# A change to a kernel

A Trainium2 kernel in raw Bass. Each change is traced through the code before it is run; then its result is given, and at the end why.

## The inputs

The reference program's inputs, by name, type and shape:

~~~text
L0_attn_x: float32 [1, 2048, 512]
L0_attn_W_DQ: float32 [128, 512]
L0_attn_W_UQ: float32 [2048, 128]
L0_attn_W_QR: float32 [1024, 128]
L0_attn_W_DKV: float32 [128, 512]
L0_attn_W_UK: float32 [2048, 128]
L0_attn_W_UV: float32 [2048, 128]
L0_attn_W_KR: float32 [64, 512]
L0_attn_W_O: float32 [512, 2048]
L0_ffn_weight: float32 [512, 512]
L0_ffn_lora_A: float32 [8, 16, 512]
L0_ffn_lora_B: float32 [8, 512, 16]
L0_ffn_router_w: float32 [8, 512]
~~~

## The kernel

This version passes the check below. Parts that the changes do not touch are left out, as marked.

~~~python
from contextlib import ExitStack
import concourse.bass as bass
from concourse import mybir
from concourse.alu_op_type import AluOpType as ALU
ACT = mybir.ActivationFunctionType
AX = mybir.AxisListType
F32 = mybir.dt.float32
F32R = mybir.dt.float32r
P = 128
SEQ = 2048
DIM = 512
KC = DIM // P
TILES = SEQ // P
HEADS = 16
# ... lines 15 to 25 left out
GROUP = 4
GROUPS = TILES // GROUP
# ... lines 28 to 33 left out
C_KR = C_Q + LAT
C_ALL = C_KR + 2 * ROT
SMALL = C_Q - C_A
COUPLES = TILES // 2
CT = 2 * P
UNITS = 2 * COUPLES
UHEADS = HEADS // 2
HQ = UHEADS * CT
HW = HQ // 2
HH = UHEADS // 2
SK = 3 * P
SV = 2 * P
def since(eng, sem, count):
    if not isinstance(count, int) or count > 0:
        eng.wait_ge(sem, count)
def raw(ap):
    return ap.bitcast(F32)
class Persistent:
    def __init__(self, nc, ctx):
        def sb(name, shape, dt):
            return ctx.enter_context(nc.sbuf_tensor(name, shape, dt))
        self.cos = sb("cos", [P, SEQ + CT], F32)
        self.sin = sb("sin", [P, SEQ + CT], F32)
        self.absorb_h = sb("absorb_h", [P, HQ], F32R)
        self.absorb_l = sb("absorb_l", [P, HQ], F32R)
        self.qr_h = sb("qr_h", [P, 2 * GT], F32R)
        self.qr_l = sb("qr_l", [P, 2 * GT], F32R)
# ... lines 61 to 67 stand in the diff
            self.q_h, self.q_l, self.rot_hh, self.rot_l0 = (
                lent.enter_context(nc.sbuf_tensor(name, [P, HQ], F32R, side="right"))
                for name in ("q_h0", "q_l0", "rot_hh0", "rot_l0"))
            self.total = lent.enter_context(nc.sbuf_tensor("total0", [P, HQ], F32, side="right"))
        self.wo = ctx.enter_context(nc.sbuf_tensor("wo", [P, HEADS, DIM], F32, side="right"))
        self.uv = ctx.enter_context(nc.sbuf_tensor("uv", [P, HEADS, LAT], F32, side="right"))
def prepare(nc, keep, x, w_all, w_uq, w_uk, w_qr, lora_b, cos, sin, keys, values, linear, turned_out):
    ctx = ExitStack()
    with ctx:
        def sb(name, shape, dt=F32):
            return ctx.enter_context(nc.sbuf_tensor(name, shape, dt))
        def ps(name, shape):
            return ctx.enter_context(nc.psum_tensor(name, shape, F32))
        def sem(name):
            return ctx.enter_context(nc.semaphore(name))
        x_all = sb("x_all", [P, TILES, DIM])
        w_stage = sb("w_stage", [P, KC, C_ALL])
        w_h = sb("w_h", [P, KC, C_ALL], F32R)
        w_l = sb("w_l", [P, KC, C_ALL], F32R)
        xn = sb("xn", [P, GROUP, DIM])
        y = sb("y", [P, GROUP, DIM])
        qr_stage = sb("qr_stage", [P, 2 * GT])
        b_stage = sb("b_stage", [P, DIM])
        b_h = sb("b_h", [P, DIM], F32R)
        b_l = sb("b_l", [P, DIM], F32R)
        xt_h = sb("xt_h", [P, KC, GT], F32R)
        xt_l = sb("xt_l", [P, KC, GT], F32R)
        key_out = sb("key_out", [P, GROUP, SK], F32R)
        value_out = sb("value_out", [P, GROUP, SV], F32R)
        small = sb("small", [P, GROUP, ER + EXPERTS])
        turn_h = sb("turn_h", [P, GROUP, P], F32R)
        turn_l = sb("turn_l", [P, GROUP, P], F32R)
        weighted = sb("weighted", [P, GROUP, ER])
        rot_a = sb("rot_a", [P, GT])
        rot_b = sb("rot_b", [P, GT])
        ident = sb("ident", [P, P])
        prod = [w_stage[:, 0, n * 512:(n + 1) * 512] for n in range(2)] + [w_stage[:, 1, n * 512:(n + 1) * 512] for n in range(2)]
# ... lines 105 to 113 stand in the diff
        rt = [sb(f"rt{n}", [P, GROUP, EXPERTS]) for n in range(5)]
        rw = sb("rw", [P, GROUP, EXPERTS])
        base_ps = ps("base_ps", [P, GROUP, DIM])
        turn_ps = ps("turn_ps", [P, 2, 512])
        work_ps = ps("work_ps", [P, 2, 512])
        x_in, x_late = [sem(f"x_in{g}") for g in range(2)], sem("x_late")
        w_in = [sem(f"w_in{c}") for c in range(KC)]
        uqk_in, rest_in, qr_in = sem("uqk_in"), sem("rest_in"), sem("qr_in")
        constants = sem("constants")
        cleared = sem("cleared")
        absorbed = sem("absorbed")
        absorb_high = sem("absorb_high")
        absorb_split = sem("absorb_split")
        w_high, w_low = sem("w_high"), sem("w_low")
        rest_high, rest_low = sem("rest_high"), sem("rest_low")
        stats_done, var_done = sem("stats_done"), sem("var_done")
        dev_done, rstd_done = sem("dev_done"), sem("rstd_done")
        norm_done = sem("norm_done")
        turned = sem("turned")
        turn_high = sem("turn_high")
        turn_used = sem("turn_used")
        worked = sem("worked")
        work_high = sem("work_high")
        work_used = sem("work_used")
        based = sem("based")
        router_x = sem("router_x")
        router_e = sem("router_e")
# ... lines 141 to 160 left out
        def _(sp):
# ... lines 162 to 171 left out
            sp.dma_start(keep.cos[:, 0:SEQ], cos).then_inc(rest_in, 16)
            sp.dma_start(keep.sin[:, 0:SEQ], sin).then_inc(rest_in, 16)
# ... lines 174 to 178 left out
            def store_rows(g):
                sp.wait_ge(work_used, WORK * g + GROUP)
                sp.dma_start(values[bass.ds(g * GROUP, GROUP), :, :].rearrange("a p n -> p a n"),
                             raw(value_out[:, :, :])).then_inc(values_out, 16)
                sp.wait_ge(rope_s, ROPE * (g + 1))
                out = keys[bass.ds(g * GROUP, GROUP), :, :]
                sp.dma_start(out[:, :, 0:2 * P].rearrange("a p n -> p a n"),
                             raw(key_out[:, :, 0:2 * P])).then_inc(keys_out, 16)
                for n in range(4):
                    rows = out[:, (n // 2) * ROT:(n // 2 + 1) * ROT, 2 * P:SK].rearrange("a (f e) n -> e f a n", e=2)
                    sp.dma_start(rows[n % 2], raw(key_out[n * HALF:(n + 1) * HALF, :, 2 * P:SK])).then_inc(keys_out, 16)
            with sp.Fori(0, GROUPS - 1) as g:
                store_rows(g)
                sp.wait_ge(y_done, GROUP * (g + 1))
                sp.dma_start(linear[bass.ds(g * GROUP, GROUP), :, :].rearrange("a p n -> p a n"),
                             y[:, :, :]).then_inc(y_out, 16)
            store_rows(GROUPS - 1)
            for n in range(2):
                sp.wait_ge(r_step, 4 * n + 4)
                sp.dma_start(turned_out[n].rearrange("w p n -> p w n"),
                             raw(rot_hl[n]).rearrange("p w e n -> p w (e n)")).then_inc(turned_stored, 16)
            for a in range(GROUP):
                t = (GROUPS - 1) * GROUP + a
                sp.wait_ge(y_done, t + 1)
                sp.dma_start(linear[t], y[:, a, :]).then_inc(y_out, 16)
            sp.wait_ge(turned_stored, 32)
            sp.wait_ge(keys_out, 16 * KEY_STORES * GROUPS)
            sp.wait_ge(values_out, 16 * GROUPS)
            sp.wait_ge(y_out, 16 * (GROUPS - 1 + GROUP))
        @block.gpsimd
# ... lines 209 to 226 stand in the diff
            def absorb():
                pe.wait_ge(uqk_in, 32)
                for h in range(HEADS):
                    mm = pe.matmul(base_ps[:, h // 4, (h % 4) * P:(h % 4 + 1) * P], uq[:, h * P:(h + 1) * P],
                                   uk[:, h * P:(h + 1) * P], start=True, stop=True)
                    if h % 8 == 7:
                        mm.then_inc(absorbed, 1)
            pe.wait_ge(constants, CONSTANTS)
            def turn_x(a, ready, n):
                pe.wait_ge(norm_done, ready + a + 1)
                since(pe, turn_used, n + a - 1)
                for c in range(KC):
                    mm = pe.transpose(turn_ps[:, a % 2, c * P:(c + 1) * P], xn[:, a, c * P:(c + 1) * P], ident[:, :])
                mm.then_inc(turned, 1)
            for a in range(GROUP):
                turn_x(a, 0, 0)
            def rotary(n, banks):
                for m in range(4):
                    w, out = slice((4 * n + m) * P, (4 * n + m + 1) * P), banks[:, m // 2, (m % 2) * CT:(m % 2 + 1) * CT]
                    pe.matmul(out, keep.qr_h[:, w], keep.cq_h[:, 0:CT], start=True, stop=False)
                    pe.matmul(out, keep.qr_h[:, w], keep.cq_l[:, 0:CT], start=False, stop=False)
                    mm = pe.matmul(out, keep.qr_l[:, w], keep.cq_h[:, 0:CT], start=False, stop=True)
                mm.then_inc(r_scored, 1)
            def group(g, first=False, last=False):
                pe.wait_ge(turn_used, TURN * g + GROUP)
                for a in range(GROUP):
                    since(pe, work_used, WORK * g + (a - 1 if a else 0))
                    n = 0
                    for c in range(KC):
                        for xs, ws in ((xt_h, w_h), (xt_l, w_h), (xt_h, w_l)):
                            mm = pe.matmul(work_ps[:, a % 2, 0:SMALL], xs[:, c, a * P:(a + 1) * P],
                                           ws[:, c, C_A:C_Q], start=(n == 0), stop=(n == 3 * KC - 1))
                            n += 1
                    mm.then_inc(worked, 1)
                for k, col in enumerate((C_KV, C_Q, C_KR)):
                    pe.wait_ge(work_used, WORK * g + GROUP + k - 1)
                    n = 0
                    for c in range(KC):
                        for ws, xs in ((w_h, xt_h), (w_l, xt_h), (w_h, xt_l)):
                            mm = pe.matmul(work_ps[:, (GROUP + k) % 2, :], ws[:, c, col:col + P], xs[:, c, :],
                                           start=(n == 0), stop=(n == 3 * KC - 1))
                            n += 1
                    mm.then_inc(worked, 1)
# ... lines 270 to 276 left out
                for a in range(GROUP):
# ... lines 278 to 281 left out
                    for c in range(KC):
                        for xs, ws in ((xt_h, w_h), (xt_l, w_h), (xt_h, w_l)):
                            mm = pe.matmul(base_ps[:, a, :], xs[:, c, a * P:(a + 1) * P], ws[:, c, 0:DIM],
                                           start=(n == 0), stop=False)
                            n += 1
                mm.then_inc(based, 1)
                if not last:
                    for a in range(GROUP):
                        turn_x(a, GROUP * (g + 1), TURN * g + GROUP)
                pe.wait_ge(weighted_done, g + 1)
                if first:
                    pe.wait_ge(rest_low, 1)
                if last:
                    pe.wait_ge(r_read, 4)
                n0 = TURN * g + (GROUP if last else 2 * GROUP)
                for a in range(GROUP):
                    pe.wait_ge(turn_used, n0 + a - 1)
                    pe.transpose(turn_ps[:, a % 2, 0:P], weighted[:, a, :], ident[:, :]).then_inc(turned, 1)
                for a in range(GROUP):
                    pe.wait_ge(turn_used, n0 + a + 1)
                    pe.matmul(base_ps[:, a, :], turn_h[:, a, :], b_h[:, :], start=False, stop=False)
                    pe.matmul(base_ps[:, a, :], turn_l[:, a, :], b_h[:, :], start=False, stop=False)
                    pe.matmul(base_ps[:, a, :], turn_h[:, a, :], b_l[:, :], start=False,
                              stop=True).then_inc(linear_done, 1)
            pe.wait_ge(w_low, KC)
            group(0, first=True)
            with pe.Fori(1, GROUPS - 1) as g:
                group(g)
            group(GROUPS - 1, last=True)
        @block.scalar
        def _(act):
# ... lines 313 to 319 stand in the diff
            def turn_x(a, n):
                act.wait_ge(turned, n + a + 1)
                nc.scalar.copy(xt_h[:, :, a * P:(a + 1) * P],
                               turn_ps[:, a % 2, :].rearrange("p (c t) -> p c t", c=KC)).then_inc(turn_high, 1)
            for a in range(GROUP):
                turn_x(a, 0)
                act.wait_ge(w_in[a], 16)
                nc.scalar.copy(w_h[:, a, :], w_stage[:, a, :]).then_inc(w_high, 1)
            def group(g, first=False, last=False):
                since(act, values_out, 16 * g)
                for a in range(GROUP):
                    act.wait_ge(worked, WORK * g + a + 1)
                    nc.scalar.copy(value_out[:, a, 0:P], work_ps[:, a % 2, C_KV - C_A:SMALL]).then_inc(work_high, 1)
                act.wait_ge(router_x, g + 1)
                nc.scalar.activation(rt[1][:, :, :], rt[0][:, :, :], ACT.Exp).then_inc(router_e, 1)
                since(act, keys_out, 16 * KEY_STORES * g)
                act.wait_ge(worked, WORK * g + GROUP + 1)
                nc.scalar.copy(key_out[:, :, 0:P],
                               work_ps[:, 0, :].rearrange("p (a t) -> p a t", a=GROUP)).then_inc(work_high, 1)
                act.wait_ge(worked, WORK * g + GROUP + 2)
                nc.scalar.copy(keep.cq_h[:, bass.ds(g * GT, GT)], work_ps[:, 1, :]).then_inc(work_high, 1)
                if first:
                    for half in range(2):
                        act.wait_ge(absorbed, half + 1)
                        nc.scalar.copy(keep.absorb_h[:, half * HW:(half + 1) * HW],
                                       base_ps[:, 2 * half:2 * half + 2, :]).then_inc(absorb_high, 1)
                    act.wait_ge(rest_in, 48)
                    nc.scalar.copy(b_h[:, :], b_stage[:, :]).then_inc(rest_high, 1)
                    act.wait_ge(qr_in, 16)
                    nc.scalar.copy(keep.qr_h[:, :], qr_stage[:, :]).then_inc(rest_high, 1)
                if not last:
                    deviations(g + 1)
                if not last:
                    act.wait_ge(based, g + 1)
                    for a in range(GROUP):
                        turn_x(a, TURN * g + GROUP)
                n0 = TURN * g + (GROUP if last else 2 * GROUP)
                for a in range(GROUP):
                    act.wait_ge(turned, n0 + a + 1)
                    nc.scalar.copy(turn_h[:, a, :], turn_ps[:, a % 2, 0:P]).then_inc(turn_high, 1)
                since(act, y_out, 16 * g)
                for a in range(GROUP):
                    act.wait_ge(linear_done, GROUP * g + a + 1)
                    nc.scalar.copy(y[:, a, :], base_ps[:, a, :]).then_inc(y_done, 1)
            group(0, first=True)
            with act.Fori(1, GROUPS - 1) as g:
                group(g)
            group(GROUPS - 1, last=True)
        @block.vector
        def _(dve):
            def statistics(g):
                for a in range(GROUP):
                    t = bass.ds(g * GROUP + a, 1)
# ... lines 373 to 388 stand in the diff
                cols = slice(a * P, (a + 1) * P)
                nc.vector.tensor_tensor(xt_l[:, :, cols], turn_ps[:, a % 2, :].rearrange("p (c t) -> p c t", c=KC),
                                        xt_h[:, :, cols], ALU.subtract).then_inc(turn_used, 1)
            dve.wait_ge(x_in[0], 16)
            statistics(0)
            inverses(0)
            for a in range(GROUP):
                normalise(0, a)
            for a in range(GROUP):
                turn_x(a, 0)
                dve.wait_ge(w_high, a + 1)
                nc.vector.tensor_tensor(w_l[:, a, :], w_stage[:, a, :], w_h[:, a, :], ALU.subtract).then_inc(w_low, 1)
            dve.wait_ge(constants, CONSTANTS)
            def group(g, first=False, last=False):
                for a in range(GROUP):
                    dve.wait_ge(work_high, (WORK - 1) * g + a + 1)
                    nc.vector.tensor_copy(small[:, a, :], work_ps[:, a % 2, 0:ER + EXPERTS])
                    nc.vector.tensor_tensor(value_out[:, a, P:SV], work_ps[:, a % 2, C_KV - C_A:SMALL],
                                            value_out[:, a, 0:P], ALU.subtract).then_inc(work_used, 1)
                shape = [P, GROUP, EXPERTS]
                logits = small[:, :, ER:ER + EXPERTS]
                ranks = order[:, :].unsqueeze(1).to_broadcast(shape)
                most = r1[:, :].unsqueeze(2).to_broadcast(shape)
                expo, best, second, rest = rt[1:]
                step = [0]
                def then(ins):
                    step[0] += 1
                    ins.then_inc(router_s, 1)
# ... lines 417 to 435 left out
                then(nc.vector.reciprocal(r1[:, :], r1[:, :]))
# ... lines 437 to 449 left out
                nc.vector.tensor_tensor(keep.cq_l[:, bass.ds(g * GT, GT)], work_ps[:, 1, :],
                                        keep.cq_h[:, bass.ds(g * GT, GT)], ALU.subtract).then_inc(work_used, 1)
# ... lines 452 to 454 left out
                nc.vector.tensor_tensor(rot_a[0:ROT, :], work_ps[0:ROT, 0, :], keep.cos[0:ROT, bass.ds(g * GT, GT)],
                                        ALU.mult).then_inc(rope_s, 1)
                nc.vector.tensor_tensor(rot_b[0:ROT, :], work_ps[ROT:P, 0, :], keep.sin[ROT:P, bass.ds(g * GT, GT)],
# ... lines 458 to 469 left out
                if first:
                    for half in range(2):
                        dve.wait_ge(absorb_high, half + 1)
                        cols = slice(half * HW, (half + 1) * HW)
                        nc.vector.tensor_tensor(keep.absorb_l[:, cols], base_ps[:, 2 * half:2 * half + 2, :].rearrange("p b n -> p (b n)"),
                                                keep.absorb_h[:, cols], ALU.subtract).then_inc(absorb_split, 1)
# ... lines 476 to 478 left out
                    nc.vector.tensor_tensor(keep.qr_l[:, :], qr_stage[:, :], keep.qr_h[:, :], ALU.subtract).then_inc(rest_low, 1)
# ... lines 480 to 497 left out
            def turn_queries(n, banks):
                dve.wait_ge(r_scored, n + 1)
                cos, sin = (w[:, 0:CT].unsqueeze(1).to_broadcast([P, 2, CT]) for w in (keep.cos, keep.sin))
# ... lines 501 to 518 left out
        self.couple, self.par = couple, par
# ... lines 520 to 525 left out
def sweep(eng, pair):
# ... lines 527 to 530 left out
        for par in range(2):
# ... lines 532 to 544 left out
    done, adds = eng.alloc_register("pairs_done"), eng.alloc_register("adds_done")
    eng.reg_mov(done, 12)
    eng.reg_mov(adds, 16)
    with eng.Fori(2, COUPLES - 1) as m:
        units(m, eng.snap(done, min_val=12, max_val=PAIRS), eng.snap(adds, min_val=16, max_val=2 * PAIRS), FULL)
        eng.reg_add(done, done, 4 * m + 4)
        eng.reg_add(adds, adds, 8 * m + 4)
    before = PAIRS - 4 * COUPLES
    units(COUPLES - 1, before, 2 * before - 2 * (UNITS - 2), FULL)
PAIRS = 2 * COUPLES * (COUPLES + 1)
EARLY = UNITS - 2
SPREADS = 3
def attend(nc, keep, top, keys, values, turned, w_uv, w_o, heads_out, sums_out, inverses):
    ctx = ExitStack()
    with ctx:
        def sb(name, shape, dt=F32):
            return ctx.enter_context(nc.sbuf_tensor(name, shape, dt))
        def sem(name):
            return ctx.enter_context(nc.semaphore(name))
        key_slot = [sb(f"key_slot{n}", [P, SK], F32R) for n in range(2)]
        value_slot = [sb(f"value_slot{n}", [P, SV], F32R) for n in range(2)]
        q_h = [top.q_h, sb("q_h1", [P, HQ], F32R)]
        q_l = [top.q_l, sb("q_l1", [P, HQ], F32R)]
        rot_hh = [top.rot_hh, sb("rot_hh1", [P, HQ], F32R)]
        rot_l0 = [top.rot_l0, sb("rot_l01", [P, HQ], F32R)]
        prob = [sb(f"prob{n}", [P, HW]) for n in range(2)]
        prob_h = [sb(f"prob_h{n}", [P, HW], F32R) for n in range(2)]
        prob_l = [sb(f"prob_l{n}", [P, HW], F32R) for n in range(2)]
        total = [top.total, sb("total1", [P, HQ])]
        head_rows = sb("head_rows", [P, HQ])
# ... lines 575 to 581 stand in the diff
        zeroed = sem("zeroed")
        keys_in, values_in = sem("keys_in"), sem("values_in")
        scored = sem("scored")
        exp_done = sem("exp_done")
        bounded = sem("bounded")
        clipped = sem("clipped")
        high_done = sem("high_done")
        begun = sem("begun")
        summed = sem("summed")
        split = sem("split")
        weighed = sem("weighed")
        out_read = sem("out_read")
        q_scored = sem("q_scored")
        q_high = sem("q_high")
        q_split = sem("q_split")
        r_scored = sem("r_scored")
        r_read = sem("r_read")
        r_step = sem("r_step")
        passed = sem("passed")
        scattered = sem("scattered")
        first_scattered = sem("first_scattered")
        summed_up = sem("summed_up")
        sums_read = sem("sums_read")
        weights_in = sem("weights_in")
        early_in, inverted, inverses_out = sem("early_in"), sem("inverted"), sem("inverses_out")
        heads_stored, sums_stored = sem("heads_stored"), sem("sums_stored")
        block = ctx.enter_context(nc.Block())
        def one_of(ap, n):
            return ap[bass.ds(n, 1), :, :].rearrange("a p n -> (a p) n")
        def gather(eng, n, par, signal):
            mine = turned[bass.ds(n, 1), :, :, :]
            for to, rows, part in ((rot_hh, 0, 0), (rot_hh, ROT, 0), (rot_l0, 0, 1)):
                eng.dma_start(raw(to[par][rows:rows + ROT, :]).rearrange("r (q n) -> r q n", q=4),
                               mine[:, part, :, :].rearrange("a (q f) (e n) -> (f e) (a q) n", q=4, e=2)).then_inc(signal, 16)
        @block.sync
        def _(sp):
            loads_before = sp.alloc_register("loads_before")
            def pair(t, unit, k, slot, kind, prev):
                loaded = 16 * t
                if not isinstance(t, int):
                    sp.reg_mov(loads_before, loaded)
                    loaded = sp.snap(loads_before, min_val=0, max_val=16 * PAIRS)
                since(sp, scored, 2 * (t - 1))
                since(sp, keys_in, loaded)
                sp.dma_start(raw(key_slot[slot][:, :]), one_of(keys, k)).then_inc(keys_in, 16)
                since(sp, weighed, 2 * (t - 1))
                since(sp, values_in, loaded)
                sp.dma_start(raw(value_slot[slot][:, :]), one_of(values, k)).then_inc(values_in, 16)
            sweep(sp, pair)
            sp.wait_ge(heads_stored, 16 * UNITS)
            sp.wait_ge(sums_stored, 16 * UNITS)
            sp.wait_ge(weights_in, 32)
            sp.wait_ge(inverses_out, 16)
        @block.gpsimd
        def _(pool):
            for n in range(2):
                nc.gpsimd.memset(raw(rot_l0[n][ROT:P, :]), 0.0).then_inc(zeroed, 1)
            def store(n):
# ... lines 640 to 646 stand in the diff
                if has_next:
                    since(pool, passed, 16 * n)
                    pool.wait_ge(q_scored, queries)
                    pool.reg_add(queries, queries, 2)
                    gather(pool, n + 1, 1 - par, scattered)
                if not first:
                    store(n - 1)
                if has_second:
                    pool.wait_ge(r_step, 4 * n + 4)
                    pool.dma_start(turned[bass.ds(n + 2, 1), :, :, :].rearrange("a w p n -> p (a w) n"),
                                   raw(rot_hl[:, :, :, :]).rearrange("p w e n -> p w (e n)")).then_inc(passed, 16)
            during(0, 0, first=True)
            during(1, 1)
            with pool.Fori(1, COUPLES - 1) as m:
                for par in range(2):
                    during(2 * m + par, par)
            during(UNITS - 2, 0, has_second=False)
            pool.wait_ge(sums_stored, 16 * EARLY)
            pool.dma_start(early_sums[:, :], sums_out[0:EARLY].rearrange("u h t -> (u h) t")).then_inc(early_in, 16)
            pool.wait_ge(scored, 2 * (PAIRS - 2 * COUPLES) + 1)
            pool.dma_start(top.wo[:, :, :], w_o).then_inc(weights_in, 16)
            during(UNITS - 1, 1, has_next=False, has_second=False)
            pool.wait_ge(summed_up, UNITS - 1)
            pool.dma_start(top.uv[:, :, :], w_uv.rearrange("p (h l) -> p h l", h=HEADS)).then_inc(weights_in, 16)
            pool.wait_ge(inverted, 1)
            pool.dma_start(inverses[0:EARLY].rearrange("u h t -> (u h) t"), early_sums[:, :]).then_inc(inverses_out, 16)
            store(UNITS - 1)
        @block.tensor
        def _(pe):
            def latent(couple, heads, half):
                tokens = bass.ds(couple * CT, CT)
                for h in range(HH):
                    head = heads * UHEADS + half * HH + h
                    w, out = slice(head * P, (head + 1) * P), score_ps[:, half, h * CT:(h + 1) * CT]
                    pe.matmul(out, keep.absorb_h[:, w], keep.cq_h[:, tokens], start=True, stop=False)
                    pe.matmul(out, keep.absorb_h[:, w], keep.cq_l[:, tokens], start=False, stop=False)
                    mm = pe.matmul(out, keep.absorb_l[:, w], keep.cq_h[:, tokens], start=False, stop=True)
                mm.then_inc(q_scored, 1)
            def rotary(couple, heads):
                tokens = bass.ds(couple * CT, CT)
                for n in range(4):
                    w = slice((4 * heads + n) * P, (4 * heads + n + 1) * P)
                    out = score_ps[:, n // 2, 512 + (n % 2) * CT:512 + (n % 2 + 1) * CT]
                    pe.matmul(out, keep.qr_h[:, w], keep.cq_h[:, tokens], start=True, stop=False)
# ... lines 691 to 700 stand in the diff
                def columns(buffer, c):
                    if kind == LATE:
                        heads = buffer[:, :].rearrange("p (h t) -> p h t", t=CT)
                        return heads[:, half * HH:(half + 1) * HH, P:CT]
                    return buffer[:, half * HW + c * 512:half * HW + (c + 1) * 512]
                for c in range(1 if kind == LATE else 2):
                    out = score_ps[:, half, c * 512:(c + 1) * 512]
                    pe.matmul(out, key_high, columns(q_h[par], c), start=True, stop=False)
                    pe.matmul(out, key_high, columns(q_l[par], c), start=False, stop=False)
                    pe.matmul(out, key_low, columns(q_h[par], c), start=False, stop=False)
                    pe.matmul(out, key_rot, columns(rot_hh[par], c), start=False, stop=False)
                    mm = pe.matmul(out, key_rot, columns(rot_l0[par], c), start=False, stop=True)
                mm.then_inc(scored, 1)
            def weigh(t, half, slot, kind, last):
                pe.wait_ge(split, 2 * t + half + 1)
                high, low = value_slot[slot][:, 0:P], value_slot[slot][:, P:SV]
                first = kind == CORNER
                for c in range(2):
                    out = out_ps[:, 2 * half + c, :]
                    cols = slice(c * 512, (c + 1) * 512)
                    p_h, p_l = prob_h[half][:, cols], prob_l[half][:, cols]
                    if kind == LATE:
                        out = out.rearrange("p (h t) -> p h t", t=CT)[:, :, P:CT]
                        cols = slice(c * 256, (c + 1) * 256)
                        p_h, p_l = (p[half][:, cols].rearrange("p (h t) -> p h t", t=P) for p in (prob_h, prob_l))
                    pe.matmul(out, high, p_h, start=first, stop=False)
                    pe.matmul(out, high, p_l, start=False, stop=False)
                    mm = pe.matmul(out, low, p_h, start=False, stop=last)
                mm.then_inc(weighed, 1)
            def pair(t, unit, k, slot, kind, prev):
# ... lines 731 to 736 left out
                    if prev == LATE:
                        since(pe, r_read, 4 * n)
                if kind == LATE and unit.has_next:
                    pe.wait_ge(q_split, 2 * n + 3)
                if kind == FULL and prev == LATE and unit.has_second:
                    pe.wait_ge(r_read, 4 * n + 4)
                since(pe, exp_done, 2 * t - 1)
                scores(0, par, slot, kind)
                if prev is not None:
                    pe.wait_ge(values_in, 16 * t)
                    if prev == CORNER:
                        since(pe, sums_read, n)
                    weigh(t - 1, 0, 1 - slot, prev, kind == CORNER)
                if kind == LATE and unit.has_next:
                    pe.wait_ge(q_split, 2 * n + 4)
                since(pe, exp_done, 2 * t)
                scores(1, par, slot, kind)
                if prev is not None:
                    if prev == CORNER:
                        since(pe, out_read, 2 * n)
                    weigh(t - 1, 1, 1 - slot, prev, kind == CORNER)
                if kind == CORNER:
                    if unit.has_next:
                        for half in range(2):
                            pe.wait_ge(exp_done, 2 * t + 1 + half)
                            latent(unit.next_couple, 1 - par, half)
# ... lines 763 to 769 stand in the diff
            latent(0, 0, 0)
            latent(0, 0, 1)
            pe.wait_ge(zeroed, 2)
            sweep(pe, pair)
            pe.wait_ge(values_in, 16 * PAIRS)
            for half in range(2):
# ... lines 776 to 782 stand in the diff
                act.wait_ge(q_scored, 2 * unit + half + 1)
                nc.scalar.copy(q_h[par][:, half * HW:(half + 1) * HW], score_ps[:, half, :]).then_inc(q_high, 1)
            def read_out(unit, half):
                if half == 0:
                    since(act, heads_stored, 16 * unit)
                nc.scalar.copy(head_rows[:, half * HW:(half + 1) * HW],
                               out_ps[:, 2 * half:2 * half + 2, :]).then_inc(out_read, 1)
# ... lines 790 to 796 stand in the diff
                def exponential(half):
                    act.wait_ge(scored, 2 * t + half + 1)
                    since(act, split, 2 * t + half - 1)
                    if kind == LATE:
                        act.wait_ge(begun, 2 * n + half + 1)
                    nc.scalar.activation(prob[half][:, 0:width], score_ps[:, half, 0:width], ACT.Exp,
                                         scale=QK_SCALE).then_inc(exp_done, 1)
                def high(half):
                    act.wait_ge(clipped, 2 * t + half + 1)
                    since(act, weighed, 2 * t + half - 1)
                    nc.scalar.copy(prob_h[half][:, 0:width], prob[half][:, 0:width]).then_inc(high_done, 1)
                def begin(half):
                    since(act, summed_up, n - 1)
                    act.wait_ge(clipped, 2 * t + half + 1)
                    nc.scalar.copy(total[par][:, half * HW:(half + 1) * HW], prob[half][:, :]).then_inc(begun, 1)
                if kind != CORNER:
                    for half in range(2):
                        exponential(half)
                        high(half)
                    return
                exponential(0)
                if prev is not None:
                    act.wait_ge(weighed, 2 * t - 1)
                    read_out(n - 1, 0)
                high(0)
                exponential(1)
                begin(0)
# ... lines 824 to 831 left out
                if prev is not None:
                    read_sums(n - 1, out_ps[:, 0, :])
# ... lines 834 to 840 left out
            read_sums(UNITS - 1, score_ps[:, 0, :])
        @block.vector
        def _(dve):
            def latent_low(unit, par, half):
                dve.wait_ge(q_high, 2 * unit + half + 1)
                cols = slice(half * HW, (half + 1) * HW)
                nc.vector.tensor_tensor(q_l[par][:, cols], score_ps[:, half, :], q_h[par][:, cols],
                                        ALU.subtract).then_inc(q_split, 1)
            def turn(n, couple):
                dve.wait_ge(r_scored, n + 1)
                tokens = bass.ds(couple * CT, CT)
                cos, sin = (w[:, tokens].unsqueeze(1).to_broadcast([P, 2, CT]) for w in (keep.cos, keep.sin))
                even, odd = (score_ps[:, eo, 512:1024].rearrange("p (g t) -> p g t", g=2) for eo in range(2))
# ... lines 854 to 866 left out
            def pair(t, unit, k, slot, kind, prev):
                n, par = unit.n, unit.par
                tokens = P if kind == LATE else CT
                for half in range(2):
# ... lines 871 to 875 left out
                    else:
# ... lines 877 to 879 left out
                        nc.vector.tensor_tensor(masked, masked, keep.causal[:, 0:P].unsqueeze(1).to_broadcast([P, HH, P]),
                                                ALU.mult).then_inc(clipped, 1)
                    if kind != CORNER:
                        sums = total[par][:, half * HW:(half + 1) * HW].rearrange("p (h t) -> p h t", t=CT)[:, :, CT - tokens:CT]
# ... lines 884 to 887 left out
                        nc.vector.tensor_tensor(sums, sums, p.rearrange("p (h t) -> p h t", t=tokens),
# ... lines 889 to 899 left out
                if kind == LATE and not unit.has_next:
                    dve.wait_ge(early_in, 16)
                    nc.vector.reciprocal(early_sums[:, :], early_sums[:, :]).then_inc(inverted, 1)
# ... lines 903 to 905 left out
def combine(nc, top, x, heads_in, sums_in, inverses, linear, out):
    ctx = ExitStack()
    with ctx:
        def sb(name, shape, dt=F32):
            return ctx.enter_context(nc.sbuf_tensor(name, shape, dt))
        def sem(name):
            return ctx.enter_context(nc.semaphore(name))
        FIRST = HEADS * 3 // 4
        late_sums = sb("late_sums", [(UNITS - EARLY) * UHEADS, CT])
# ... lines 915 to 925 left out
        sum_ps = ctx.enter_context(nc.psum_tensor("sum_ps", [P, 2, DIM], F32))
# ... lines 927 to 945 left out
        def tile_of(ap, t):
            return ap[bass.ds(t, 1), :, :].rearrange("a p n -> (a p) n")
# ... lines 948 to 950 left out
        def _(sp):
            def load_rows(t, par):
                since(sp, rows_split, 2 * (t - 1))
                tokens = slice(par * P, (par + 1) * P)
                for half in range(2):
                    unit, heads = bass.ds(t - par + half, 1), slice(half * UHEADS, (half + 1) * UHEADS)
                    sp.dma_start(rows[par][:, heads, :], heads_in[unit, :, :].rearrange(
                        "a p (h t) -> (a p) h t", t=CT)[:, :, tokens]).then_inc(rows_in[par], 16)
            def load_scale(t, par):
                tokens = slice(par * P, (par + 1) * P)
                for half in range(2):
                    unit, heads = bass.ds(t - par + half, 1), slice(half * UHEADS, (half + 1) * UHEADS)
                    sp.dma_start(scale[par][:, heads, :], inverses[unit, :, tokens].to_broadcast(
                        [P, UHEADS, P])).then_inc(scale_in[par], 16)
# ... lines 965 to 985 left out
            for par in range(2):
                store(TILES - 2 + par, par)
# ... lines 988 to 990 left out
        def _(pe):
# ... lines 992 to 995 left out
            def couple(n):
                for par in range(2):
                    t = 2 * n + par
                    since(pe, times[par], n)
                    for half in range(2):
                        pe.wait_ge(rows_split, 2 * t + half + 1)
                        for h in range(half * UHEADS, (half + 1) * UHEADS):
                            pe.matmul(sum_ps[:, par, :], rows_h[par][:, h, :], merged_h[:, h, :], start=(h == 0), stop=False)
                            pe.matmul(sum_ps[:, par, :], rows_h[par][:, h, :], merged_l[:, h, :], start=False, stop=False)
                            mm = pe.matmul(sum_ps[:, par, :], rows_l[par][:, h, :], merged_h[:, h, :],
                                           start=False, stop=(h == HEADS - 1))
                    mm.then_inc(projected[par], 1)
# ... lines 1008 to 1011 left out
        def _(act):
            def high_rows(t, par, n):
                since(act, projected[par], n)
                for half in range(2):
                    heads = slice(half * UHEADS, (half + 1) * UHEADS)
                    act.wait_ge(scaled, 2 * t + half + 1)
                    nc.scalar.copy(rows_h[par][:, heads, :], rows[par][:, heads, :]).then_inc(rows_high, 1)
# ... lines 1019 to 1022 left out
            for h in range(HEADS):
# ... lines 1024 to 1026 left out
                nc.scalar.copy(merged_h[:, h, :], merge_ps[:, h % 4, :]).then_inc(merge_high, 1)
# ... lines 1028 to 1035 left out
        def _(dve):
            def scale_rows(t, par, n):
                dve.wait_ge(rows_in[par], 32 * (n + 1))
                dve.wait_ge(scale_in[par], 32 * (n + 1))
                for half in range(2):
                    heads = slice(half * UHEADS, (half + 1) * UHEADS)
                    nc.vector.tensor_tensor(rows[par][:, heads, :], rows[par][:, heads, :], scale[par][:, heads, :],
                                            ALU.mult).then_inc(scaled, 1)
                for half in range(2):
                    heads = slice(half * UHEADS, (half + 1) * UHEADS)
# ... lines 1046 to 1065 left out
            for h in range(HEADS):
                if h == FIRST:
                    scale_rows(0, 0, 0)
                    dve.wait_ge(sums_loaded, 16)
                    nc.vector.reciprocal(late_sums[:, :], late_sums[:, :]).then_inc(inverted, 1)
# ... lines 1071 to 1077 left out
            scale_rows(TILES - 1, 1, COUPLES - 1)
            gates(TILES - 1, 1)
            finish(TILES - 2, 0, COUPLES - 1)
            finish(TILES - 1, 1, COUPLES - 1)
def program(nc, x, w_all, w_uq, w_uk, w_qr, lora_b, w_uv, w_o, cos, sin, out):
    keys = nc.dram_tensor("keys", [TILES, P, SK], F32, kind="Internal").ap()
    values = nc.dram_tensor("values", [TILES, P, SV], F32, kind="Internal").ap()
    linear = nc.dram_tensor("linear", [TILES, P, DIM], F32, kind="Internal").ap()
    heads_rows = nc.dram_tensor("heads_rows", [UNITS, P, HQ], F32, kind="Internal").ap()
    sums = nc.dram_tensor("sums_rows", [UNITS, UHEADS, CT], F32, kind="Internal").ap()
    inverses = nc.dram_tensor("inverses", [UNITS, UHEADS, CT], F32, kind="Internal").ap()
    turned = nc.dram_tensor("turned", [UNITS, 2, P, 1024], F32, kind="Internal").ap()
    with ExitStack() as ctx:
        with ExitStack() as first_phases:
            keep = Persistent(nc, first_phases)
            prepare(nc, keep, x, w_all, w_uq, w_uk, w_qr, lora_b, cos, sin, keys, values, linear, turned)
            top = Top(nc, ctx)
            attend(nc, keep, top, keys, values, turned, w_uv, w_o, heads_rows, sums, inverses)
        combine(nc, top, x, heads_rows, sums, inverses, linear, out)
# ... lines 1097 to 1126 left out
~~~

## The check

Each version is built for the chip and then run in the instruction-level simulator with its race detector on. The run must end, and the outputs must be finite and agree with the reference within bounds. A version can fail by a data race, a semaphore race, a deadlock, NaN or inf, wrong values, a read of memory that it has not written, or a refusal by the build. The simulator fills memory that was never written with NaN and refuses most reads of bytes that still belong to an earlier tile.

## Change 1, to the kernel above

~~~diff
--- before.py
+++ after.py
@@ -61,7 +61,7 @@
         self.cq_h = sb("cq_h", [P, SEQ + CT], F32R)
         self.cq_l = sb("cq_l", [P, SEQ + CT], F32R)
         self.causal = sb("causal", [P, CT], F32)
-        self.strip = sb("strip", [P, 2 * UHEADS - 1], F32)
+        self.ones = sb("ones", [P, 32], F32)
 class Top:
     def __init__(self, nc, ctx):
         with ExitStack() as lent:
@@ -105,9 +105,9 @@
         rot_f = w_stage[:, 2, 0:1024].rearrange("p (e n) -> p e n", e=2)
         rot_hl = [x_all[:, 4 * n:4 * n + 4, :].bitcast(F32R).rearrange("p (w e) n -> p w e n", w=2) for n in range(2)]
         stats = sb("stats", [P, GROUP, 6])
-        moments = sb("moments", [P, TILES, 2])
+        moments = sb("moments", [P, GROUP, 2])
         deviation = sb("deviation", [P, GROUP])
-        rstd = sb("rstd", [P, TILES])
+        rstd = sb("rstd", [P, GROUP])
         eps = sb("eps", [P, 1])
         order = sb("order", [P, EXPERTS])
         r1 = sb("r1", [P, GROUP])
@@ -209,18 +209,17 @@
         def _(pool):
             nc.gpsimd.memset(ident[:, :], 0.0).then_inc(cleared, 1)
             nc.gpsimd.memset(keep.causal[:, :], 1.0).then_inc(cleared, 1)
-            nc.gpsimd.memset(keep.strip[:, :], 0.0).then_inc(cleared, 1)
             nc.gpsimd.memset(eps[:, :], EPS).then_inc(constants, 1)
             for e in range(EXPERTS):
                 nc.gpsimd.memset(order[:, e:e + 1], float(EXPERTS - e)).then_inc(constants, 1)
             for t in (keep.cos, keep.sin, raw(keep.cq_h[:, :]), raw(keep.cq_l[:, :])):
                 nc.gpsimd.memset(t[:, SEQ:SEQ + CT], 0.0).then_inc(constants, 1)
-            pool.wait_ge(cleared, 3)
+            pool.wait_ge(cleared, 2)
             nc.gpsimd.affine_select(out=ident[:, :], in_=ident[:, :], compare_op=ALU.not_equal, fill=1.0,
                                     base=0, pattern=[[-1, P]], channel_multiplier=1).then_inc(constants, 1)
             nc.gpsimd.affine_select(out=keep.causal[:, :], in_=keep.causal[:, :], compare_op=ALU.is_ge, fill=0.0,
                                     base=0, pattern=[[1, CT]], channel_multiplier=-1).then_inc(constants, 1)
-            nc.gpsimd.memset(keep.strip[:, UHEADS - 1:UHEADS], 1.0).then_inc(constants, 1)
+            nc.gpsimd.memset(keep.ones[:, :], 1.0).then_inc(constants, 1)
         CONSTANTS = 1 + EXPERTS + 4 + 3
         @block.tensor
         def _(pe):
@@ -313,7 +312,7 @@
             def deviations(g):
                 act.wait_ge(var_done, g + 1)
                 since(act, rstd_done, g)
-                nc.scalar.activation(deviation[:, :], moments[:, bass.ds(g * GROUP, GROUP), 1], ACT.Sqrt,
+                nc.scalar.activation(deviation[:, :], moments[:, :, 1], ACT.Sqrt,
                                      bias=eps[:, 0:1]).then_inc(dev_done, 1)
             act.wait_ge(constants, CONSTANTS)
             deviations(0)
@@ -373,16 +372,16 @@
                     nc.vector.bn_stats(stats[:, a, :], x_all[:, t, :].rearrange("p a n -> p (a n)")).then_inc(stats_done, 1)
                 for a in range(GROUP):
                     dve.wait_ge(stats_done, GROUP * g + a + 1)
-                    ins = nc.vector.bn_aggr(moments[:, bass.ds(g * GROUP + a, 1), :].rearrange("p a n -> p (a n)"), stats[:, a, :])
+                    ins = nc.vector.bn_aggr(moments[:, a, :], stats[:, a, :])
                 ins.then_inc(var_done, 1)
             def inverses(g):
                 dve.wait_ge(dev_done, g + 1)
-                nc.vector.reciprocal(rstd[:, bass.ds(g * GROUP, GROUP)], deviation[:, :]).then_inc(rstd_done, 1)
+                nc.vector.reciprocal(rstd[:, :], deviation[:, :]).then_inc(rstd_done, 1)
                 dve.wait_ge(rstd_done, g + 1)
             def normalise(g, a):
                 t = g * GROUP + a
                 nc.vector.tensor_scalar(xn[:, a, :], x_all[:, bass.ds(t, 1), :].rearrange("p a n -> p (a n)"),
-                                        moments[:, bass.ds(t, 1), 0], rstd[:, bass.ds(t, 1)],
+                                        moments[:, a, 0:1], rstd[:, a:a + 1],
                                         ALU.subtract, ALU.mult).then_inc(norm_done, 1)
             def turn_x(a, n):
                 dve.wait_ge(turn_high, n + a + 1)
@@ -575,7 +574,7 @@
         prod = [sb(f"prod{n}", [P, 512]) for n in range(4)]
         rot_f = sb("rot_f", [P, 2, 512])
         rot_hl = sb("rot_hl", [P, 2, 2, 512], F32R)
-        sums = sb("sums", [UHEADS, CT])
+        sums = sb("sums", [P, 512])
         early_sums = sb("early_sums", [EARLY * UHEADS, CT])
         score_ps = ctx.enter_context(nc.psum_tensor("score_ps", [P, 2, HW], F32))
         out_ps = ctx.enter_context(nc.psum_tensor("out_ps", [P, 4, 512], F32))
@@ -640,7 +639,8 @@
                 pool.wait_ge(out_read, 2 * n + 2)
                 pool.dma_start(one_of(heads_out, n), head_rows[:, :]).then_inc(heads_stored, 16)
                 pool.wait_ge(sums_read, n + 1)
-                pool.dma_start(one_of(sums_out, n), sums[:, :]).then_inc(sums_stored, 16)
+                pool.dma_start(one_of(sums_out, n).rearrange("(q g) t -> q (g t)", g=2),
+                               sums[:, :].rearrange("(q r) n -> q r n", r=32)[:, 0, :]).then_inc(sums_stored, 16)
             queries = pool.alloc_register("queries")
             pool.reg_mov(queries, 3)
             def during(n, par, first=False, has_next=True, has_second=True):
@@ -691,10 +691,10 @@
                     pe.matmul(out, keep.qr_h[:, w], keep.cq_l[:, tokens], start=False, stop=False)
                     mm = pe.matmul(out, keep.qr_l[:, w], keep.cq_h[:, tokens], start=False, stop=True)
                 mm.then_inc(r_scored, 1)
-            def sum_up(par, out):
-                for h in range(UHEADS):
-                    mm = pe.matmul(out, keep.strip[:, UHEADS - 1 - h:2 * UHEADS - 1 - h],
-                                   total[par][:, h * CT:(h + 1) * CT], start=(h == 0), stop=(h == UHEADS - 1))
+            def sum_up(par, bank):
+                for q in range(4):
+                    mm = pe.matmul(bank[q * 32:(q + 1) * 32, :], keep.ones[:, :],
+                                   total[par][:, q * 512:(q + 1) * 512], start=True, stop=True)
                 mm.then_inc(summed_up, 1)
             def scores(half, par, slot, kind):
                 key_high, key_low, key_rot = (key_slot[slot][:, n * P:(n + 1) * P] for n in range(3))
@@ -763,7 +763,7 @@
                     if prev is not None:
                         pe.wait_ge(summed, unit.added)
                         pe.wait_ge(out_read, 2 * n - 1)
-                        sum_up(1 - par, out_ps[0:UHEADS, 0, 0:CT])
+                        sum_up(1 - par, out_ps[:, 0, :])
                     if unit.has_second:
                         pe.wait_ge(q_split, 2 * n + 4)
                         rotary(unit.couple + 1, par)
@@ -776,7 +776,7 @@
                 weigh(PAIRS - 1, half, 1, FULL, True)
             pe.wait_ge(exp_done, 2 * PAIRS)
             pe.wait_ge(summed, 2 * (PAIRS - UNITS))
-            sum_up(1, score_ps[0:UHEADS, 0, 0:CT])
+            sum_up(1, score_ps[:, 0, 0:512])
         @block.scalar
         def _(act):
             def latent_high(unit, par, half):
@@ -790,7 +790,7 @@
             def read_sums(n, bank):
                 act.wait_ge(summed_up, n + 1)
                 since(act, sums_stored, 16 * n)
-                nc.scalar.copy(sums[:, :], bank[0:UHEADS, 0:CT]).then_inc(sums_read, 1)
+                nc.scalar.copy(sums[:, :], bank[:, 0:512]).then_inc(sums_read, 1)
             def pair(t, unit, k, slot, kind, prev):
                 n, par = unit.n, unit.par
                 width = HW // 2 if kind == LATE else HW
~~~

### Trace

1. Hunks in order.
   - `Persistent`: `strip` [P,15] becomes `ones` [P,32] F32.
   - `prepare` buffers: `moments` [P,16,2] becomes [P,4,2], and `rstd` [P,16] becomes [P,4].
   - Pool: one clear removed, `cleared` wait 3 becomes 2, `ones` memset to 1.0.
   - ACT `deviations` reads `moments[:, :, 1]`.
   - DVE `bn_aggr` and `tensor_scalar` index `moments` and `rstd` by `a`, not by tile; `reciprocal` writes all of `rstd`.
   - `attend`: `sums` [8,256] becomes [P,512].
   - Pool `store`: the sums DMA reads partitions 0, 32, 64, 96.
   - PE `sum_up`: 8 accumulating matmuls become 4 separate ones in four partition quadrants.
   - Both call sites pass a full bank; `read_sums` copies [P,512].

2. Constants. The increments of `constants` are 1 (eps), EXPERTS (order), 4 (tails), two affine selects and one `ones` memset, so `CONSTANTS = 1 + EXPERTS + 4 + 3` is still met exactly. `cleared` has two increments left, `ident` and `causal`, and the wait is 2. The removed clear of `strip` protected only its own second memset; `ones` is written once. PE waits `constants` before anything else, so `ones` is written before `sum_up` reads it in `attend`, which follows on the same PE queue.

3. Does one copy of `moments` suffice across groups? At g=0, DVE runs `statistics(0)`, and the last `bn_aggr` raises `var_done` to 1. ACT waits 1, reads `moments[:, :, 1]` as [P,4] and raises `dev_done`. `inverses(0)` waits `dev_done` 1, so the ACT read ends before any later DVE write. `normalise(0,a)` then reads `moments[:, a, 0:1]`, a [P,1] scalar, for a=0..3.

4. Can `statistics(1)` overwrite `moments` before `normalise(0,3)` has read it? The prologue calls `normalise(0, a)` and then `turn_x(a, 0)`. DVE `turn_x` waits `turn_high` n+a+1; ACT raises that after `turned`, and PE raises `turned` after `norm_done` ready+a+1. Once `turn_high` has reached 4, all four normalisations have completed. Group 0 starts after this, so the next `bn_aggr` follows a semaphore chain and does not depend on queue order alone.

5. Middle trip, g=1. ACT's `group(1)` calls `deviations(2)`, waiting `var_done` 3 and `rstd_done` 2. Its turns use `TURN * g + GROUP`, so group 2's rows are turned inside group 1. PE waits `norm_done` 8+a+1 there. The DVE call sites for later groups lie in lines left out. The printed ACT and PE counts still fix one group ahead: aggregation for group 2 belongs to trip 1, after the trip-0 turns of group 1 consumed `norm_done` 8. On the last trip `deviations` is skipped.

6. `rstd` follows the same path. `inverses(g)` writes [P,4] from `deviation` [P,4] and waits `rstd_done` g+1 before `normalise` reads `rstd[:, a:a+1]`. The next write is a whole group later, after the turn chain of step 4. That closes the write-after-read question for the second shrunken buffer.

7. New matmul operands. `keep.ones[:, :]` is K=128, M=32; `total[par][:, q*512:(q+1)*512]` is 128×512 F32; the output is `bank[q*32:(q+1)*32, :]`, 32 partitions by 512 fp32, exactly one 2 KiB bank. Starts are 0, 32, 64, 96. The Trainium skill's TensorE page allows column tiles at those starts and puts an M=32 output at partitions 32j to 32j+32. Both inputs are F32, as the earlier pair was.

8. Does `start=True` four times in one bank erase earlier results? The skill's PSUM page limits the clear to bank × written quadrants and says it clears bits, not data. Each matmul covers its own quadrant and is a complete sum with `stop=True`. Nothing accumulates afterwards, so no q harms another.

9. Is the wider bank free? In the corner, `sum_up` waits `summed` and `out_read` 2n-1, which is `read_out(n-1, 0)`: banks 0 and 1, all 128 partitions. Bank 0 is therefore drained. ACT's remaining read, half 1, uses banks 2 and 3. The next writer of bank 0 is `weigh(t-1, 0, ...)` with prev CORNER, which waits `sums_read` n; `read_sums(n-1)` raises it to n after copying the whole bank. At n=1 that is 1, at n=15 it is 15. The corner `weigh` starts with `start=True` over full columns, so leftover data and bits are replaced.

10. Final call: `score_ps[:, 0, 0:512]` is the first bank of half 0. PE waits `exp_done` 2*PAIRS, so the last ACT score reads are over. `q_split` was waited before those scores overwrote the latents, and no later latent is issued because the last unit has no next. ACT waits `summed_up` 16.

11. `summed_up` is raised only by the q=3 matmul. The skill's TensorE page says matmuls start and complete in program order, column-tiled ones included, so the single increment covers all four. All 128 rows are written, so the [P,512] copy into `sums` reads no stale or NaN rows.

12. Values and layout. Row 32q+r holds the column sums of `total` columns 512q to 512q+511, meaning head 2q tokens 0..255 and then head 2q+1. The DMA source takes r=0: shape [4,512], dim 0 stepping 32 partitions. The destination `(q g) t -> q (g t)` with g=2 turns [8,256] into [4,512], row q holding heads 2q and 2q+1. These agree. The skill's DMA page takes the partition from dim 0, which is the only dim stepping partitions here. `sums` is rewritten only after `sums_stored` 16n.

13. Space in `attend`, bytes per partition. Persistent: 18432+16384+8192+18432+1024+128 = 62592. Top: 40960. Locals: slots 5120, four queries 32768, probabilities 24576, `total1` 8192, `head_rows` 8192, `prod` 8192, `rot_f` 4096, `rot_hl` 8192, `sums` 2048, `early_sums` 1024, in all 102400. The sum is 205952 against about 212992, leaving 7040. `prepare` shrinks by 144 and grows by 68.

14. Weighing. No ordering, layout or space fault appears. The riskiest new access is the matmul output at partition 96, with the sparse-partition DMA next; legal column starts and the dim-0 partition step support them. The reuse of `moments` is closed by `pe.wait_ge(norm_done, ready + a + 1)` feeding `turn_high`. What remains is a builder refusal of an operand or a use of `strip` in an unprinted line. The forecast is a pass.

Verdict before the run: it passes the check (chance of passing: 86 in 100).

### Result

The version was refused by the build.

~~~text
AssertionError: Cannot rearrange SBTensorHandle or PSumTensorHandle across different partitions
  line 634, in attend: @block.gpsimd
  line 659, in _: during(1, 1)
  line 653, in during: store(n - 1)
  line 643, in store: sums[:, :].rearrange("(q r) n -> q r n", r=32)[:, 0, :]).then_inc(sums_stored, 16)
~~~

## Trying a fix

The build refuses this rearrange of an on-chip tensor across partitions. It stops in `store(0)`, reached from `during(1, 1)`. The source of the sums DMA splits dim 0 of `sums`, the 128 partitions, by `"(q r) n -> q r n"` with `r=32`. Change 1 set this off when it replaced `sums[:, :]`; the regrouping of the DRAM destination was evaluated before it and is accepted.

A repair can read partitions 0, 32, 64 and 96 by plain slices. Four DMAs do so, each moving one row of 512 values to heads 2q and 2q+1. Each adds 16, so one store now adds 64, and the three waits on `sums_stored` (ACT, SP and Pool) must count 64 per unit. A stepped partition slice would keep one DMA, but no printed line uses one.

~~~diff
--- before.py
+++ after.py
@@ -629,5 +629,5 @@
             sweep(sp, pair)
             sp.wait_ge(heads_stored, 16 * UNITS)
-            sp.wait_ge(sums_stored, 16 * UNITS)
+            sp.wait_ge(sums_stored, 64 * UNITS)
             sp.wait_ge(weights_in, 32)
             sp.wait_ge(inverses_out, 16)
@@ -640,6 +640,7 @@
                 pool.dma_start(one_of(heads_out, n), head_rows[:, :]).then_inc(heads_stored, 16)
                 pool.wait_ge(sums_read, n + 1)
-                pool.dma_start(one_of(sums_out, n).rearrange("(q g) t -> q (g t)", g=2),
-                               sums[:, :].rearrange("(q r) n -> q r n", r=32)[:, 0, :]).then_inc(sums_stored, 16)
+                for q in range(4):
+                    pool.dma_start(one_of(sums_out, n).rearrange("(q g) t -> q (g t)", g=2)[q:q + 1, :],
+                                   sums[q * 32:q * 32 + 1, :]).then_inc(sums_stored, 16)
             queries = pool.alloc_register("queries")
             pool.reg_mov(queries, 3)
@@ -662,5 +663,5 @@
                     during(2 * m + par, par)
             during(UNITS - 2, 0, has_second=False)
-            pool.wait_ge(sums_stored, 16 * EARLY)
+            pool.wait_ge(sums_stored, 64 * EARLY)
             pool.dma_start(early_sums[:, :], sums_out[0:EARLY].rearrange("u h t -> (u h) t")).then_inc(early_in, 16)
             pool.wait_ge(scored, 2 * (PAIRS - 2 * COUPLES) + 1)
@@ -790,5 +791,5 @@
             def read_sums(n, bank):
                 act.wait_ge(summed_up, n + 1)
-                since(act, sums_stored, 16 * n)
+                since(act, sums_stored, 64 * n)
                 nc.scalar.copy(sums[:, :], bank[:, 0:512]).then_inc(sums_read, 1)
             def pair(t, unit, k, slot, kind, prev):
~~~

The slices leave the partition dim whole, so the refusal goes. ACT waits for 64n before rewriting `sums`, and the next four stores follow the `sums_read` that it then raises. Pool waits for 64 times 14 after exactly 14 stores, and SP for 64 times 16. No buffer grows. The remaining risk is in code that the refusal hid: the matmul output starting at partition 96, or a wait in an unprinted line. A pass is likelier than not. Chance of passing: 80 in 100.

The patched version passed the check.

The run confirms that the sums store now builds and that its layout and all counts on `sums_stored` pass the check; the patched version was not run on a chip. The patch cures the fault for the check and keeps the change. It gives up the single sums DMA for four per unit. Plain slices are the repair that was tried, not shown to be the only one. The new waits keep the old order, counted by 64. The output at partition 96, a risk in the forecast, was accepted.

## Why change 1 failed

The deciding rule is the builder's, given by its message: in raw Bass, `rearrange` on an SBUF or PSUM tensor (an `SBTensorHandle` or `PSumTensorHandle`) may not regroup partitions. It judges the view as that view is made, before `[:, 0, :]` can drop r, so it does not matter that only four partitions would remain. The rule fits the SBUF page of the Trainium skill, which takes an operand's partitions from dim 0 alone. Before the change, `sums[:, :]` on `[UHEADS, CT]` needed no regrouping.

On a chip. The build refuses this version, so no program exists and nothing reaches a chip.

The trace in hindsight. Step 12 went wrong. It wrote "The DMA source takes r=0: shape [4,512], dim 0 stepping 32 partitions" and judged only the view left after indexing. It assumed that the builder accepts the intermediate `(q r) n -> q r n`. There r is a non-leading dim that steps whole partitions. The dim-0 rule that step 12 cited is about the operand that an instruction gets, so meeting it after the index did not show that the builder accepts the view before the index. The SBUF stores printed in the passing kernel select partitions by slices such as `key_out[n * HALF:(n + 1) * HALF, :, 2 * P:SK]`, and the patched version does the same. Step 14 named a refusal only as a remainder, and leaned on the dim-0 step of step 12 for the DMA.

Step 13's sum holds on the printed allocations. It did not decide the result.

To carry over. When a change to a raw Bass kernel regroups an SBUF or PSUM tensor with `rearrange`, check whether the pattern regroups dim 0, the partitions: on an `SBTensorHandle` or `PSumTensorHandle` such a view is refused as it is made, even if a later index would leave partitions in dim 0 alone.
